# A change to a kernel

A Trainium2 kernel in raw Bass. Each change is traced through the code before it is run; then its result is given, and at the end why.

## The inputs

From the reference program:

~~~python
kernel_name = 'mk_xattn_ffn_d1_seqx_r8_88a702'
~~~

The reference program's inputs, by name, type and shape:

~~~text
x: float32 [1, 1024, 128]
ctx_1024: float32 [1, 6404, 128]
L0_xattn_Wq: float32 [128, 128]
L0_xattn_bq: float32 [128]
L0_xattn_Wk: float32 [128, 128]
L0_xattn_bk: float32 [128]
L0_xattn_Wv: float32 [128, 128]
L0_xattn_bv: float32 [128]
L0_xattn_Wo: float32 [128, 128]
L0_xattn_bo: float32 [128]
L0_ffn_ln1_w: float32 [128]
L0_ffn_ln1_b: float32 [128]
L0_ffn_ln2_w: float32 [128]
L0_ffn_ln2_b: float32 [128]
L0_ffn_Wqkv: float32 [128, 384]
L0_ffn_bqkv: float32 [384]
L0_ffn_Wo: float32 [128, 128]
L0_ffn_bo: float32 [128]
L0_ffn_gate_W: float32 [128, 8]
L0_ffn_fc1_w: float32 [8, 512, 128]
L0_ffn_fc1_b: float32 [8, 512]
L0_ffn_fc2_w: float32 [8, 128, 512]
L0_ffn_fc2_b: float32 [8, 128]
~~~

## The kernel

This version passes the check below. Parts that the changes do not touch are left out, as marked.

~~~python
from contextlib import ExitStack
import numpy as np
import concourse.bass as bass
from concourse import mybir
F32 = mybir.dt.float32
BF16 = mybir.dt.bfloat16
U32 = mybir.dt.uint32
ALU = mybir.AluOpType
ACT = mybir.ActivationFunctionType
AX = mybir.AxisListType
P = 128
D = 128
H, HD = 16, 8
N = 1024
NB = N // P
SK = 6404
KT = SK // P
TAIL = SK - KT * P
SKP = KT * P + 32
HG = 4
NG = H // HG
QH = 512
NHALF = N // QH
UNITS = NG * NHALF
QB = QH // P
PARTS = 3
PROD = PARTS * PARTS * HD
ROWS1 = 96
ROWS2 = ROWS1 + PARTS
VC = HD + 1
STEP = 3
TURNS = (KT - 2) // STEP
MCH = TURNS + 1
MK = SK // MCH
MW = SK - (MCH - 1) * MK
CW = 512
CHUNKS = -(-SK // CW)
KRING = 5
VG = -(-KT // 4)
E, F, FC = 8, 512, 4
SCALE = float(np.float32(1.0) / np.sqrt(np.float32(HD)))
EPS = 1e-5
TILES = HG * QB
SLOTS = 4
AHEAD = 2
SPU = 1 + HG * KT
APU = 1 + KT
ORDER = ((0, "max", 1, "max", 2, "max", "values", "max", 3, "max"),
         (0, "max", 1, "max", 2, "max", "values", "max", 3, "max"),
         (0, "max", 1, "max", "max", 2, "max", "values", "max", 3, "max"))
ORDER_LAST = ((0, 1, 2, 3, "values"),) * STEP
assert MW <= 512 and SPU % 3 == 0 and TURNS * STEP == KT - 2
assert TILES % SLOTS == 0 and sum(o.count("max") for o in ORDER) == TILES
ACT_TURNS = ((0, 3), (3, 5), (5, TURNS))
PE_TURNS = ((0, 1), (1, 2), (2, 6), (6, 7), (7, TURNS))
def with_output(step):
    return 1 if 2 <= step < UNITS else 0
def first_use(step):
    n = AHEAD
    for s in range(step):
        n += TILES * MCH + with_output(s) + 1 - (AHEAD if s == UNITS - 1 else 0)
    return n
def loop_use(step):
    return first_use(step) + with_output(step) + TILES - AHEAD
def tile_use(u, t):
    if t < AHEAD:
        return t if u == 0 else maxima_use(u - 1) - AHEAD + t
    return first_use(u) + t - AHEAD if t < 2 * AHEAD else loop_use(u) - TILES + t
def maxima_use(step):
    return first_use(step + 1) - 1
def output_use(u):
    return first_use(u + 2) + AHEAD if u + 2 < UNITS else first_use(UNITS) + u + 2 - UNITS
def kts2(half):
    return (half + 1) * QB
def cols2(half, kt):
    return max(0, kt - half * QB) * P
def order2():
    HANDOVER = 200
    pe = lambda columns, passes=1: passes * columns / 2.4
    vector = lambda columns: 65 + columns / 0.96
    scalar = lambda columns: 190 + columns / 1.2 - 140
    side = []
    for u in range(UNITS):
        side += [("max", u, t) for t in range(HG * QB)]
        side.insert(len(side) - (HG * QB - AHEAD if u else 0), ("rows", u - 1, 0)) if u else None
    side.append(("rows", UNITS - 1, 0))
    main = [(w, u, x) for u in range(UNITS) for kt in range(kts2(u % NHALF) + 1)
            for w, x in ([("score", (kt, h)) for h in range(HG)] if kt < kts2(u % NHALF) else [])
            + ([("values", kt - 1)] if kt else [])]
    items, now, dve, act = [], 0.0, 0.0, 0.0
    slot, scores = [0.0, 0.0], [0.0] * 3
    ready, exps, oa, outs = {}, {}, {}, []
    while side or main:
        starts = []
        free = slot[0]
        if outs and main[:1] != [] and oa[outs[0]] <= now or outs and not main:
            starts.append((max(now, free, oa[outs[0]]) - 1, 0, ("out", outs[0], 0)))
        if side:
            w, u, t = side[0]
            after = ready["parts", u] if w == "rows" else 0.0
            starts.append((max(now, free, after), 1, side[0]))
        if main:
            w, u, x = main[0]
            half = u % NHALF
            if w == "score" and ("rows", u) in ready:
                starts.append((max(now, scores[0], ready["rows", u]), 2, main[0]))
            if w == "values":
                starts.append((max(now, exps[u, x]), 2, main[0]))
        start, _, item = min(starts)
        items.append(item)
        w, u, x = item
        half = u % NHALF
        start = max(start, now)
        if w in ("max", "rows", "out"):
            if w == "max":
                columns = (half * QB + x % QB + 1) * P
                now = start + pe(columns + P)
                dve = max(dve, now + HANDOVER) + vector(columns)
                if x == HG * QB - 1:
                    ready["parts", u] = dve + 1600
            if w == "rows":
                now = start + pe(QH, 2)
                dve = max(dve, now + HANDOVER) + vector(QH)
                act = max(act, now + HANDOVER) + (HG - 1) * scalar(QH)
                ready["rows", u] = max(act, dve) + HANDOVER
            if w == "out":
                now = start + pe(QH, 4)
                dve = max(dve, now + HANDOVER) + 600
                outs.pop(0)
            slot = [slot[1], (max(dve, act) if w == "rows" else dve) + HANDOVER]
            if w != "out":
                side.pop(0)
        else:
            main.pop(0)
            columns = QH - cols2(half, x[0] if w == "score" else x)
            if w == "score":
                now = start + pe(columns + P * (x[0] >= half * QB))
                act = max(act, now + HANDOVER) + scalar(columns)
                scores = scores[1:] + [act + HANDOVER]
                exps[u, x[0]] = act + HANDOVER
            else:
                now = start + pe(columns, 4) + 60
                if x == kts2(half) - 1:
                    act = max(act, now + HANDOVER) + scalar(QH)
                    oa[u] = act + HANDOVER
                    outs.append(u)
    return items + [("out", u, 0) for u in outs]
ITEMS2 = order2()
SLOTTED2 = [x for x in ITEMS2 if x[0] in ("max", "rows", "out")]
USE2 = {x: n for n, x in enumerate(SLOTTED2)}
def build(nc, A):
    ctx = ExitStack()
    with ctx:
        def sb(name, shape, dt=F32):
            return ctx.enter_context(nc.sbuf_tensor(name, shape, dt))
        def sem(name):
            return ctx.enter_context(nc.semaphore(name))
        ps = ctx.enter_context(nc.psum_tensor("ps", [P, 8, 512], F32))
        ACC = 7
        score_bank = lambda n: 4 + n % 3
        LAST_RING = [4, 5, 6, output_use(UNITS - 1) % SLOTS]
        WAY_A, WAY_B = [b for b in range(SLOTS) if b not in (output_use(UNITS - 1) % SLOTS,
                                                             output_use(UNITS - 2) % SLOTS)]
        WAY_C = output_use(UNITS - 2) % SLOTS
        unit_bank = lambda u, n: LAST_RING[n % len(LAST_RING)] if u == UNITS - 1 else score_bank(n)
        kparts = nc.dram_tensor("kparts", [PARTS, P, SKP], BF16, kind="Internal").ap()
        qparts = nc.dram_tensor("qparts", [PARTS, P, N], BF16, kind="Internal").ap()
        k2parts = nc.dram_tensor("k2parts", [PARTS, P, N], BF16, kind="Internal").ap()
        q2parts = nc.dram_tensor("q2parts", [PARTS, P, N], BF16, kind="Internal").ap()
        KS = sb("KS", [P, 2, HG * SKP], BF16)
        keys = [KS[:, p, :].rearrange("r (h n) -> r h n", h=HG) for p in range(2)]
        ctxT = KS[:, 1, 0:2 * SK].bitcast(F32)
        flat = KS[:, :, :].rearrange("r a n -> r (a n)")
        q2s = [flat[:, a:a + H * QH].rearrange("r (h n) -> r h n", h=H) for a in (0, 2 * H * QH)]
        k2s = [flat[:, a:a + H * QH].rearrange("r (h n) -> r h n", h=H) for a in (H * QH, HG * SKP)]
        w0 = HG * SKP + H * QH
        fc1 = flat[:, w0:w0 + 2 * E * F].bitcast(F32).rearrange("d (e f) -> d e f", e=E)
        fc2 = flat[:, w0 + 2 * E * F:w0 + 4 * E * F].bitcast(F32).rearrange(
            "f (e c d) -> f e c d", e=E, c=FC)
        QU = sb("QU", [P, 3, HG, QH], BF16)
        V = sb("V", [P, KT, H, VC])
        V2 = V[:, 0:NB, :, :]
        VTAIL = sb("VTAIL", [P, NG, P])
        VST = sb("VST", [P, STEP, HG, 32])
        PR = sb("PR", [P, STEP, HG, QH])
        PRf = PR[:, :, :, :].rearrange("k a h q -> k (a h q)")
        PTAIL = sb("PTAIL", [P, QH])
        OA = sb("OA", [P, QH])
        OX = sb("OX", [P, NB, D])
        X = sb("X", [P, NB, D])
        Z = sb("Z", [P, NB, D])
        NX = sb("NX", [P, NB, D])
        XT = sb("XT", [P, N])
        PM = sb("PM", [P, HG, QB, MCH])
        C32 = sb("C32", [P, HG, QB])
        C3 = sb("C3", [P, HG, QB, PARTS], BF16)
        RD = sb("RD", [P, QB, HG])
        st = sb("st", [P, NB, 6])
        mv = sb("mv", [P, NB, 2])
        ve = sb("ve", [P, NB])
        sd = sb("sd", [P, NB])
        rs = sb("rs", [P, NB])
        nt = sb("nt", [P, NB])
        ident = sb("ident", [P, P])
        identb = sb("identb", [P, P], BF16)
        maskk = sb("maskk", [P, P], BF16)
        maskq = sb("maskq", [P, P], BF16)
        iota = sb("iota", [P, E])
        sel = sb("sel", [PARTS * E, E, P], BF16)
        wq, wk, wv, wo, wo2 = (sb(n, [P, D]) for n in ("wq", "wk", "wv", "wo", "wo2"))
        wqkv = sb("wqkv", [P, 3 * D])
        gw = sb("gw", [P, E])
        cols = sb("cols", [P, 4])
        b1c = sb("b1c", [P, E * FC])
        fc2b = sb("fc2b", [E, D])
        rows = {n: sb("r_" + n, [P, D]) for n in ("bv", "bo", "l1w", "l1b", "l2w", "l2b", "bv2", "bo2")}
        top = sb("top", [P, NB, E])
        topi = sb("topi", [P, NB, E], U32)
        topf = sb("topf", [P, NB, 2])
        gts = sb("gts", [P, 4, NB])
        dg = sb("dg", [P, 2, NB, E])
        dg3 = sb("dg3", [P, NB, PARTS, E], BF16)
        dgr = sb("dgr", [P, NB, E])
        QUf = QU[:, :, :, :].rearrange("r a h n -> r (a h n)")
        gT = QUf[0:E, 0:2 * N].bitcast(F32)
        gT3 = QUf[0:PARTS * E, 2 * N:3 * N]
        kr = PRf[:, 0:KRING * CW].rearrange("p (a n) -> p a n", a=KRING)
        qf = PRf[:, KRING * CW:KRING * CW + N]
        qr = PRf[:, KRING * CW + N:KRING * CW + 2 * N]
        s0 = KRING * CW + 2 * N
        q3 = PRf[:, s0:s0 + PARTS * N // 2].bitcast(BF16).rearrange("p (j n) -> p j n", j=PARTS)
        K3 = KS[:, 1, 2 * SK:2 * SK + KRING * PARTS * CW].rearrange("p (a j n) -> p a j n", a=KRING, j=PARTS)
        def split_place(half, k):
            place = PRf if half else flat[:, 2 * H * QH:HG * SKP].bitcast(F32)
            a = k * (2 * QH + PARTS * QH // 2)
            return (place[:, a:a + QH], place[:, a + QH:a + 2 * QH],
                    place[:, a + 2 * QH:a + 2 * QH + PARTS * QH // 2].bitcast(BF16).rearrange(
                        "p (j n) -> p j n", j=PARTS))
        splits = [[split_place(half, k) for k in range(2)] for half in range(NHALF)]
        half_blocks = [slice(half * QB, (half + 1) * QB) for half in range(NHALF)]
        ctx_in = [sem(f"ctx_in{c}") for c in range(CHUNKS)]
        names = """x_in wkv_in wq_in par_in const_in late_in pad_in
            kstored0 kstored1 kstored2 kstored3 kstored4 rows_in0 rows_in1 qstored keys_in0 keys_in1 qu_in0 qu_in1 qu_in2 zrows_in
            k_proj k_p1 k_r1 k_p2 k_p3 v_proj v_out ones_set
            ln_var ln_sqrt xn_ready xt_psum xt_ready q_proj q_f32 q_p1 q_r1 q_p2 q_p3
            p1_ready p1_free max_parts shift_rows shift_rows2 shift2_rows s_ready exp_done av_done acc_copied
            vst_ready ox_ready chain
            ot_psum ot_ready y_ready nx_ready nxt_psum nxt_ready q2_proj k2_proj v2_proj
            q2_f32 q2_p1 q2_r1 q2_p2 q2_p3 k2_f32 k2_p1 k2_r1 k2_p2 k2_p3 v2_out
            q2stored k2stored q2_in k2_in moe_in k2r_free
            o2t_psum o2t_ready y2_ready n2_ready n2t_psum n2t_ready gl_ready gate_d gate_e
            dg_ready gt_psum gt_ready h_psum h_gelu g_psum h_gated h_used yt_copied
            yo_psum out_ready out_done""".split()
        S = {n: sem(n) for n in names}
        kstored = [S[f"kstored{a}"] for a in range(KRING)]
        keys_in = [S["keys_in0"], S["keys_in1"]]
        qu_in = [S["qu_in0"], S["qu_in1"], S["qu_in2"]]
        cwidth = lambda c: min(CW, SK - c * CW)
        PLAN = [("xt", 0), ("v", 0), ("qf", 0), ("v", 1), ("q1", 0), ("v", 2), ("q2", 0)]
        PLAN += [("v", n) for n in range(3, VG)] + [("vt", 0)]
        BASE1 = output_use(UNITS - 1) + 1 + SLOTS - 2
        READY2 = 1 - (SLOTS - 2)
        SBASE2 = [SPU * UNITS]
        ABASE2 = [APU * UNITS]
        for u in range(UNITS):
            SBASE2.append(SBASE2[-1] + HG * kts2(u % NHALF))
            ABASE2.append(ABASE2[-1] + kts2(u % NHALF))
        block = ctx.enter_context(nc.Block())
        @block.sync
        def _(sp):
            def put(dst, src, s):
                sp.dma_start(dst, src).then_inc(s, 16)
            put(X[:, :, :], A["x"].rearrange("a (b p) d -> p (a b) d", p=P), S["x_in"])
            put(wk[:, :], A["Wk"], S["wkv_in"])
            put(cols[:, :], A["cols"], S["wkv_in"])
            for c in range(CHUNKS):
                a, w = c * CW, cwidth(c)
                put(ctxT[:, a:a + w], A["ctxT"][:, a:a + w], ctx_in[c])
                if c == 3:
                    put(ident[:, :], A["ident"], S["const_in"])
                    put(wq[:, :], A["Wq"], S["wq_in"])
                    put(wv[:, :], A["Wv"], S["wq_in"])
                    put(rows["bv"][:, :], A["bv"].to_broadcast([P, D]), S["wq_in"])
            put(kparts[:, :, SK:SKP], A["zeros"].rearrange("j p n -> j p n"), S["pad_in"])
            put(identb[:, :], A["identb"], S["const_in"])
            def stage_queries(u):
                g, half = divmod(u, NHALF)
                src = qparts[:, :, half * QH:(half + 1) * QH].rearrange("j (h d) n -> j d h n", d=HD)
                for j in range(PARTS):
                    for i in range(PARTS):
                        r = (PARTS * j + i) * HD
                        put(QU[r:r + HD, u % 3, :, :], src[i, :, g * HG:(g + 1) * HG, :], qu_in[u % 3])
            def stage_keys(g, parts=range(PARTS)):
                src = kparts.rearrange("j (h d) n -> j d h n", d=HD)
                for j in parts:
                    for i in range(PARTS):
                        r = (PARTS * j + i) * HD
                        put(keys[g % 2][r:r + HD, :, :], src[j, :, g * HG:(g + 1) * HG, :], keys_in[g % 2])
            for c in range(CHUNKS):
                sp.wait_ge(S["k_p3"], c + 1)
                a, w = c * CW, cwidth(c)
                put(kparts[:, :, a:a + w].rearrange("j p n -> p j n"), K3[:, c % KRING, :, 0:w], kstored[c % KRING])
            for r in range(KRING):
                sp.wait_ge(kstored[r], 16 * len(range(r, CHUNKS, KRING)))
            sp.wait_ge(S["pad_in"], 16)
            stage_keys(0, [0])
            sp.wait_ge(S["q_p3"], 1)
            put(qparts.rearrange("j p n -> p j n"), q3, S["qstored"])
            stage_keys(0, [1, 2])
            sp.wait_ge(S["qstored"], 16)
            stage_queries(0)
            put(keys[0][PROD:ROWS2, :, :], A["padrows"][:, None, :].to_broadcast([ROWS2 - PROD, HG, SKP]),
                S["rows_in0"])
            put(QU[PROD:ROWS1, :, :, :].rearrange("r a h n -> r (a h n)"), A["zrows"], S["zrows_in"])
            stage_queries(1)
            stage_queries(2)
            for n in ("bo", "l1w", "l1b", "l2w", "l2b", "bv2", "bo2"):
                put(rows[n][:, :], A[n].to_broadcast([P, D]), S["late_in"])
            for dst, n in ((wo, "Wo"), (wo2, "Wo2"), (wqkv, "Wqkv"), (gw, "gw"), (b1c, "b1c"), (fc2b, "fc2b"),
                           (maskk, "maskk"), (maskq, "maskq"), (iota, "iota")):
                put(dst[:, :], A[n], S["late_in"])
            put(sel[:, :, :], A["sel"], S["late_in"])
            sp.wait_ge(S["av_done"], 1)
            put(keys[1][PROD:ROWS2, :, :], A["padrows"][:, None, :].to_broadcast([ROWS2 - PROD, HG, SKP]),
                S["rows_in1"])
            stage_keys(1)
            def fixed_rows(dst, name, a, b, s):
                put(dst[a:b, :, :], A[name][:, None, 0:QH].to_broadcast([b - a, H, QH]), s)
            def rows_of(half):
                fixed_rows(q2s[half], "zrows", PROD, ROWS1, S["q2_in"])
                fixed_rows(k2s[half], "padrows", PROD, ROWS2, S["k2_in"])
            def stage_half(half):
                n = slice(half * QH, (half + 1) * QH)
                for k, (t, parts) in enumerate((("q2", q2parts), ("k2", k2parts))):
                    sp.wait_ge(S[t + "_p3"], half + 1)
                    put(parts[:, :, n].rearrange("j p n -> p j n"), splits[half][k][2], S[t + "stored"])
                for k, (t, parts, dst) in enumerate((("q2", q2parts, q2s), ("k2", k2parts, k2s))):
                    sp.wait_ge(S[t + "stored"], 16 * (half + 1))
                    src = parts[:, :, n].rearrange("j (h d) n -> j d h n", d=HD)
                    for j in range(PARTS):
                        for i in range(PARTS):
                            r = (PARTS * j + i) * HD
                            put(dst[half][r:r + HD, :, :], src[j if k else i], S[t + "_in"])
            for u in range(UNITS):
                sp.wait_ge(S["av_done"], 1 + APU * (u + 1))
                if u + 3 < UNITS:
                    stage_queries(u + 3)
                if u % NHALF == NHALF - 1 and u // NHALF + 2 < NG:
                    stage_keys(u // NHALF + 2)
                if u == UNITS - 3:
                    rows_of(0)
                if u == UNITS - 2:
                    stage_half(0)
                    fixed_rows(q2s[1], "zrows", PROD, ROWS1, S["q2_in"])
            fixed_rows(k2s[1], "padrows", PROD, ROWS2, S["k2_in"])
            stage_half(1)
            put(fc1, A["fc1T"], S["moe_in"])
            put(fc2, A["fc2T"], S["moe_in"])
            for half in range(NHALF):
                sp.wait_ge(S["out_ready"], half + 1)
                put(A["out"].rearrange("a (b p) d -> p (a b) d", p=P)[:, half * QB:(half + 1) * QB, :],
                    NX[:, half * QB:(half + 1) * QB, :], S["out_done"])
            sp.wait_ge(S["out_done"], 16 * NHALF)
        @block.gpsimd
        def _(pool):
            pool.memset(V[:, :, :, HD:VC], 1.0).then_inc(S["ones_set"], 1)
            pool.memset(VTAIL[:, :, :], 0.0).then_inc(S["ones_set"], 1)
            pool.memset(VST[:, :, :, :], 0.0).then_inc(S["ones_set"], 1)
            pool.wait_ge(S["ones_set"], 3)
            for h in range(HG):
                pool.memset(VTAIL[32 * h:32 * h + TAIL, :, 32 * h + HD:32 * h + VC], 1.0).then_inc(S["ones_set"], 1)
            pool.wait_ge(S["ones_set"], 3 + HG)
            pool.wait_ge(S["v_out"], VG)
            def stage(u, kt, slot):
                if u or not (isinstance(kt, int) and kt < STEP):
                    pool.wait_ge(S["av_done"], APU * u + kt - 1)
                g = u // NHALF
                pool.tensor_copy(VST[:, slot, :, 0:VC], V[:, bass.ds(kt, 1), g * HG:(g + 1) * HG, :]
                                 .rearrange("k a h c -> k (a h) c")).then_inc(S["vst_ready"], 1)
            for u in range(UNITS):
                stage(u, 0, 0)
                stage(u, 1, 1)
                with pool.Fori(0, TURNS) as i:
                    for j in range(STEP):
                        stage(u, i * STEP + (j + 2), (j + 2) % STEP)
        @block.scalar
        def _(act):
            def ln_sqrt(n, blocks=slice(0, NB)):
                act.wait_ge(S["ln_var"], n)
                act.activation(sd[:, blocks], ve[:, blocks], ACT.Sqrt).then_inc(S["ln_sqrt"], 1)
            act.wait_ge(S["wkv_in"], 32)
            ln_sqrt(1)
            for c in range(CHUNKS + 1):
                if c < CHUNKS:
                    w = cwidth(c)
                    act.wait_ge(S["k_proj"], c + 1)
                    if c >= KRING:
                        act.wait_ge(kstored[c % KRING], 16 * (c // KRING))
                    act.activation(K3[:, c % KRING, 0, 0:w], ps[:, score_bank(c), 0:w], ACT.Identity,
                                   bias=cols[:, 1:2]).then_inc(S["k_p1"], 1)
                if c >= 1:
                    b, w = (c - 1) % KRING, cwidth(c - 1)
                    act.wait_ge(S["k_r1"], c)
                    act.activation(K3[:, b, 1, 0:w], kr[:, b, 0:w], ACT.Copy).then_inc(S["k_p2"], 1)
            for kind, c in PLAN:
                for half in range(NHALF):
                    q = slice(half * QH, (half + 1) * QH)
                    if kind == "q1":
                        act.wait_ge(S["q_f32"], half + 1)
                        act.activation(q3[:, 0, q], qf[:, q], ACT.Copy).then_inc(S["q_p1"], 1)
                    if kind == "q2":
                        act.wait_ge(S["q_r1"], half + 1)
                        act.activation(q3[:, 1, q], qr[:, q], ACT.Copy).then_inc(S["q_p2"], 1)
            def exp_tile(n, dst, src):
                act.wait_ge(S["s_ready"], n + 1)
                act.activation(dst, src, ACT.Exp).then_inc(S["exp_done"], 1)
            def exp_keys(u, kt, at):
                if u or not (isinstance(kt, int) and kt < STEP):
                    act.wait_ge(S["av_done"], APU * u + kt - 1)
                for h in range(HG):
                    first = isinstance(kt, int) and kt == 0
                    n = h if first else 1 + HG * kt + h
                    bank = unit_bank(u, h if first else 1 + HG * at + h)
                    exp_tile(SPU * u + n, PR[:, at % STEP, h, :], ps[:, bank, :])
            def shift_rows(u, dst, bank):
                for h in (0, 1):
                    act.activation(dst[:, h, :], ps[32 * h:32 * h + PARTS, bank, :], ACT.Copy)\
                       .then_inc(S["shift_rows"], 1)
            for step in range(UNITS + 1):
                u = step - 1
                if u >= 0:
                    exp_keys(u, 0, 0)
                    if u:
                        act.wait_ge(S["av_done"], 1 + APU * u)
                    exp_tile(SPU * u + HG, PTAIL[:, :], ps[:, unit_bank(u, HG), :])
                    exp_keys(u, 1, 1)
                    for begin, end in ACT_TURNS if u == UNITS - 1 else ((0, TURNS),):
                        if begin:
                            ln_sqrt(2 if begin == ACT_TURNS[1][0] else 3, half_blocks[0])
                        with act.Fori(begin, end) as i:
                            for j in range(STEP):
                                exp_keys(u, i * STEP + (j + 2), j + 2)
                if step < UNITS:
                    n = maxima_use(step)
                    act.wait_ge(S["p1_ready"], n + 1)
                    shift_rows(step, QU[ROWS1:ROWS2, step % 3, :, :], n % SLOTS)
                if u >= 0:
                    act.wait_ge(S["av_done"], 1 + APU * (u + 1))
                    if u:
                        act.wait_ge(S["p1_free"], output_use(u - 1) + 1 + SLOTS)
                    act.activation(OA[:, :], ps[:, ACC, :], ACT.Copy).then_inc(S["acc_copied"], 1)
            ln_sqrt(4, half_blocks[1])
            ln_sqrt(5, half_blocks[1])
            for part, after in ((0, "_f32"), (1, "_r1")):
                for k, t in enumerate(("q2", "k2")):
                    f, r, parts = splits[1][k]
                    act.wait_ge(S[t + after], 2 - part)
                    act.activation(parts[:, part, :], r if part else f, ACT.Copy).then_inc(S[t + f"_p{part + 1}"], 1)
            for what, u, x in ITEMS2:
                g, half = divmod(u, NHALF)
                if what == "score":
                    kt, h = x
                    a = ABASE2[u] + kt
                    if h == 0:
                        act.wait_ge(S["av_done"], a - STEP + 2)
                    if u == 0 and kt == 0 and h == 0:
                        act.wait_ge(S["q2stored"], 32)
                        act.wait_ge(S["k2stored"], 32)
                    c0 = cols2(half, kt)
                    n = SBASE2[u] + HG * kt + h
                    exp_tile(n, PR[:, a % STEP, h, c0:QH], ps[:, score_bank(n), c0:QH])
                if what == "values" and x == kts2(half) - 1:
                    act.wait_ge(S["av_done"], 1 + ABASE2[u + 1])
                    if u:
                        act.wait_ge(S["p1_free"], BASE1 + USE2["out", u - 1, 0] + 1 + 2)
                    act.activation(OA[:, :], ps[:, ACC, :], ACT.Copy).then_inc(S["acc_copied"], 1)
                if what == "rows":
                    n = BASE1 + USE2[what, u, x]
                    act.wait_ge(S["p1_ready"], n + READY2)
                    for h in range(HG - 1):
                        act.activation(q2s[half][ROWS1:ROWS2, g * HG + h, :],
                                       ps[32 * h:32 * h + PARTS, 2 * (n % 2), :], ACT.Copy)\
                           .then_inc(S["shift2_rows"], 1)
            act.wait_ge(S["o2t_psum"], 2)
            act.activation(XT[:, QH:N], ps[:, 1, :], ACT.Copy).then_inc(S["o2t_ready"], 1)
            ln_sqrt(6)
            act.wait_ge(S["n2t_psum"], 2)
            act.activation(XT[:, QH:N], ps[:, 5, :], ACT.Copy).then_inc(S["n2t_ready"], 1)
            act.wait_ge(S["gate_d"], 1)
            act.activation(gts[:, 1, :], gts[:, 0, :], ACT.Exp).then_inc(S["gate_e"], 1)
            for m in range(NHALF * E * FC):
                e, c = (m // FC) % E, m % FC
                act.wait_ge(S["h_psum"], m + 1)
                if m >= 4:
                    act.wait_ge(S["h_gated"], m - 3)
                act.activation(PRf[:, (m % 4) * QH:(m % 4 + 1) * QH], ps[:, m % 4, :], ACT.Gelu,
                               bias=b1c[:, e * FC + c:e * FC + c + 1]).then_inc(S["h_gelu"], 1)
            for half in range(NHALF):
                act.wait_ge(S["h_used"], (half + 1) * E * FC)
                act.activation(XT[:, half * QH:(half + 1) * QH], ps[:, 6 + half, :], ACT.Copy)\
                   .then_inc(S["yt_copied"], 1)
        @block.vector
        def _(dve):
            chained = [0]
            maxima_out = [0]
            def link(ins):
                chained[0] += 1
                ins.then_inc(S["chain"], 1)
                dve.wait_ge(S["chain"], chained[0])
            lns = [0]
            def layernorm(src, dst, last, blocks=slice(0, NB)):
                bs = range(blocks.start, blocks.stop)
                for b in bs:
                    i = dve.bn_stats(st[:, b, :], src[:, b, :])
                link(i)
                for b in bs:
                    i = dve.bn_aggr(mv[:, b, :], st[:, b, :])
                link(i)
                lns[0] += 1
                v, r, t = ve[:, blocks], rs[:, blocks], nt[:, blocks]
                dve.tensor_scalar(v, mv[:, blocks, 1], EPS, None, ALU.add).then_inc(S["ln_var"], 1)
                dve.wait_ge(S["ln_sqrt"], lns[0])
                link(dve.reciprocal(r, sd[:, blocks]))
                link(dve.tensor_tensor(t, r, r, ALU.mult))
                link(dve.tensor_tensor(t, t, v, ALU.mult))
                link(dve.tensor_scalar(t, t, -0.5, 1.5, ALU.mult, ALU.add))
                link(dve.tensor_tensor(r, r, t, ALU.mult))
                for b in bs:
                    i = dve.tensor_scalar(dst[:, b, :], src[:, b, :], mv[:, b, 0:1], rs[:, b:b + 1],
                                          ALU.subtract, ALU.mult)
                last(i)
            def over_rows(dst, in0, row, op, blocks=slice(0, NB)):
                n = blocks.stop - blocks.start
                return dve.tensor_tensor(dst[:, blocks, :], in0[:, blocks, :],
                                         row[:, None, :].to_broadcast([P, n, D]), op)
            dve.wait_ge(S["x_in"], 16)
            layernorm(X, NX, lambda i: i.then_inc(S["xn_ready"], 1))
            vb = rows["bv"][:, :].rearrange("p (h d) -> p h d", d=HD)
            dve.wait_ge(S["wkv_in"], 32)
            for c in range(CHUNKS + 1):
                if c < CHUNKS:
                    b, w = c % KRING, cwidth(c)
                    dve.wait_ge(S["k_p1"], c + 1)
                    if c >= KRING:
                        dve.wait_ge(S["k_p3"], c - KRING + 1)
                    dve.scalar_tensor_tensor(out=kr[:, b, 0:w], in0=ps[:, score_bank(c), 0:w], scalar=cols[:, 1:2],
                                             in1=K3[:, b, 0, 0:w], op0=ALU.add, op1=ALU.subtract)\
                       .then_inc(S["k_r1"], 1)
                if c >= 1:
                    b, w = (c - 1) % KRING, cwidth(c - 1)
                    dve.wait_ge(S["k_p2"], c)
                    dve.tensor_tensor(K3[:, b, 2, 0:w], kr[:, b, 0:w], K3[:, b, 1, 0:w],
                                      ALU.subtract).then_inc(S["k_p3"], 1)
            for kind, c in PLAN:
                for half in range(NHALF):
                    q = slice(half * QH, (half + 1) * QH)
                    if kind == "xt":
                        dve.wait_ge(S["xt_psum"], half + 1)
                        dve.tensor_copy(XT[:, q], ps[:, half, :]).then_inc(S["xt_ready"], 1)
                    if kind == "qf":
                        dve.wait_ge(S["q_proj"], half + 1)
                        dve.tensor_scalar(qf[:, q], ps[:, 2 + half, :], cols[:, 0:1], SCALE,
                                          ALU.add, ALU.mult).then_inc(S["q_f32"], 1)
                    if kind == "q1":
                        dve.wait_ge(S["q_p1"], half + 1)
                        dve.tensor_tensor(qr[:, q], qf[:, q], q3[:, 0, q], ALU.subtract).then_inc(S["q_r1"], 1)
                if kind == "q2":
                    dve.wait_ge(S["q_p2"], NHALF)
                    dve.tensor_tensor(q3[:, 2, :], qr, q3[:, 1, :], ALU.subtract).then_inc(S["q_p3"], 1)
                if kind == "v":
                    n = min(4, KT - 4 * c)
                    dve.wait_ge(S["v_proj"], c + 1)
                    dve.wait_ge(S["wq_in"], 48)
                    dve.tensor_tensor(V[:, 4 * c:4 * c + n, :, 0:HD],
                                      ps[:, score_bank(CHUNKS + c), 0:n * D].rearrange("p (t h d) -> p t h d", t=n, d=HD),
                                      vb[:, None, :, :].to_broadcast([P, n, H, HD]), ALU.add)\
                       .then_inc(S["v_out"], 1)
                if kind == "vt":
                    dve.wait_ge(S["av_done"], 1)
                    dve.wait_ge(S["ones_set"], 3 + HG)
                    for h in range(HG):
                        r = slice(32 * h, 32 * h + TAIL)
                        i = dve.tensor_tensor(
                            VTAIL[r, :, 32 * h:32 * h + HD],
                            ps[r, SLOTS - 1, 0:D].rearrange("p (g h d) -> p g h d", g=NG, d=HD)[:, :, h, :],
                            vb[r, :, :].rearrange("p (g h) d -> p g h d", g=NG)[:, :, h, :], ALU.add)
                        i.then_inc(S["p1_free"], 1)
            def negated_maxima_parts(partial):
                if partial is not None:
                    link(dve.tensor_reduce(C32[:, :, :], partial, AX.X, ALU.max, negate=True))
                for part in range(PARTS - 1):
                    link(dve.tensor_copy(C3[:, :, :, part], C32[:, :, :]))
                    link(dve.tensor_tensor(C32[:, :, :], C32[:, :, :], C3[:, :, :, part], ALU.subtract))
                dve.tensor_copy(C3[:, :, :, PARTS - 1], C32[:, :, :]).then_inc(S["max_parts"], 1)
                maxima_out[0] += 1
                dve.wait_ge(S["max_parts"], maxima_out[0])
            def negated_maxima_rows(dst, bank, n):
                dve.wait_ge(S["p1_ready"], n)
                dve.tensor_copy(dst[:, 2, :], ps[64:64 + PARTS, bank, :]).then_inc(S["shift_rows2"], 1)
                dve.tensor_copy(dst[:, 3, :], ps[96:96 + PARTS, bank, :]).then_inc(S["p1_free"], 1)
            def normalise(g, half, bank, n):
                dve.wait_ge(S["p1_ready"], n)
                t = ps[:, bank, :].rearrange("p (b h c) -> p b h c", b=QB, c=32)
                link(dve.reciprocal(RD[:, :, :], t[:, :, :, HD]))
                o = OX[:, half * QB:(half + 1) * QB, g * HG * HD:(g + 1) * HG * HD]
                dve.tensor_tensor(o.rearrange("p b (h d) -> p b h d", d=HD), t[:, :, :, 0:HD],
                                  RD[:, :, :, None].to_broadcast([P, QB, HG, HD]), ALU.mult)\
                   .then_inc(S["p1_free"], 1)
            def reduce_tile(n, t, bank, at):
                h, qb = divmod(t, QB)
                dve.wait_ge(S["p1_ready"], n + 1)
                dve.tensor_reduce(PM[:, h, qb, at], ps[:, bank, 0:MW], AX.X, ALU.max).then_inc(S["p1_free"], 1)
            def reduce_first(u, tiles):
                for t in tiles:
                    n = tile_use(u, t)
                    reduce_tile(n, t, n % SLOTS, slice(0, 1))
            reduce_first(0, range(AHEAD))
            for step in range(UNITS):
                reduce_first(step, range(AHEAD, 2 * AHEAD))
                if with_output(step):
                    n = output_use(step - 2)
                    normalise(*divmod(step - 2, NHALF), n % SLOTS, n + 1)
                reduce_first(step, range(2 * AHEAD, TILES))
                n0 = loop_use(step)
                with dve.Fori(0, TURNS) as i:
                    for t in range(TILES):
                        reduce_tile(n0 + TILES * i + t, t, (n0 + t) % SLOTS, bass.ds(i + 1, 1))
                dve.wait_ge(S["p1_free"], n0 + TILES * TURNS + SLOTS)
                negated_maxima_parts(PM[:, :, :, :])
                if step < UNITS - 1:
                    reduce_first(step + 1, range(AHEAD))
                n = maxima_use(step)
                negated_maxima_rows(QU[ROWS1:ROWS2, step % 3, :, :], n % SLOTS, n + 1)
            v2b = rows["bv2"][:, :].rearrange("p (h d) -> p h d", d=HD)
            dve.wait_ge(S["late_in"], 16 * 17)
            for half in range(NHALF):
                n = output_use(UNITS - 2 + half)
                normalise(NG - 1, half, n % SLOTS, n + 1)
                blocks = half_blocks[half]
                columns = slice(half * QH, (half + 1) * QH)
# ... lines 641 to 654 left out
                dve.wait_ge(S["q2_proj"], half + 1)
                dve.tensor_scalar(fq, ps[:, WAY_B, :], cols[:, 2:3], SCALE, ALU.add, ALU.mult)\
                   .then_inc(S["q2_f32"], 1)
                dve.wait_ge(S["k2_proj"], half + 1)
                dve.tensor_scalar(fk, ps[:, WAY_A, :], cols[:, 3:4], None, ALU.add).then_inc(S["k2_f32"], 1)
                if half == 0:
                    dve.wait_ge(S["q2_f32"], 1)
# ... lines 662 to 756 left out
        def _(pe):
            def transposes(src, banks, ready):
                for half, bank in enumerate(banks):
                    for b in range(QB):
                        i = pe.transpose(ps[:, bank, b * P:(b + 1) * P], src[:, half * QB + b, :], ident[:, :])
                    i.then_inc(ready, 1)
# ... lines 763 to 796 left out
            def fill(n):
                pe.wait_ge(S["p1_free"], n + 1)
            def max_tile(u, n, t, bank, k0):
                h, qb = divmod(t, QB)
                fill(n)
                pe.matmul(ps[:, bank, 0:MW], QU[0:PROD, u % 3, h, qb * P:(qb + 1) * P],
                          keys[(u // NHALF) % 2][0:PROD, h, bass.ds(k0, MW)],
                          start=True, stop=True).then_inc(S["p1_ready"], 1)
            def score_tile(u, kt, h, bank):
                k = h if isinstance(kt, int) and kt == 0 else 1 + HG * kt + h
                n = SPU * u + k
                if u == UNITS - 1:
                    first = isinstance(k, int) and k < len(LAST_RING)
                    pe.wait_ge(S["exp_done"], SPU * u if first else n - len(LAST_RING) + 1)
                elif not isinstance(n, int) or n >= 3:
                    pe.wait_ge(S["exp_done"], n - 2)
                pe.matmul(ps[:, bank, :], keys[(u // NHALF) % 2][0:ROWS2, h, bass.ds(kt * P, P)],
                          QU[0:ROWS2, u % 3, h, :], start=True, stop=True).then_inc(S["s_ready"], 1)
            def values(u, kt, slot):
                first = isinstance(kt, int) and kt == 0
                pe.wait_ge(S["exp_done"], SPU * u + (HG if first else 1 + HG * (kt + 1)))
                pe.wait_ge(S["vst_ready"], KT * u + kt + 1)
                if first and u:
                    pe.wait_ge(S["acc_copied"], u)
                for h in range(HG):
                    i = pe.matmul(ps[32 * h:32 * h + 32, ACC, :], VST[:, slot, h, :],
                                  PR[:, slot, h, :], start=first, stop=False, skip_group_check=True,
                                  tile_position=(0, 32 * h))
                i.then_inc(S["av_done"], 1)
                return i
            def maxima_rows(n, bank):
                fill(n)
                for h in range(HG):
                    for b in range(QB):
                        i = pe.matmul(ps[32 * h:32 * h + PARTS, bank, b * P:(b + 1) * P],
                                      C3[:, h, b, :], identb[:, :], start=True, stop=True,
                                      tile_position=(0, 32 * h))
                i.then_inc(S["p1_ready"], 1)
            def output_blocks(n, bank, copies):
                pe.wait_ge(S["acc_copied"], copies)
                fill(n)
                for b in range(QB):
                    i = pe.transpose(ps[:, bank, b * P:(b + 1) * P], OA[:, b * P:(b + 1) * P], ident[:, :])
                i.then_inc(S["p1_ready"], 1)
            def transpose_output(half):
                if half == 0:
                    pe.wait_ge(S["late_in"], 16 * 17)
                pe.wait_ge(S["p1_free"], output_use(UNITS - 2 + half) + 1 + SLOTS)
                for b in range(QB):
                    i = pe.transpose(ps[:, WAY_A, b * P:(b + 1) * P], OX[:, half * QB + b, :], ident[:, :])
                i.then_inc(S["ot_psum"], 1)
            def project_output(half):
                pe.wait_ge(S["ot_ready"], half + 1)
                for b in range(QB):
                    t = half * QB + b
                    i = pe.matmul(ps[:, WAY_B, b * D:(b + 1) * D], XT[:, t * P:(t + 1) * P], wo[:, :],
                                  start=True, stop=True)
                i.then_inc(S["y_ready"], 1)
            def transpose_normalised(half):
                pe.wait_ge(S["nx_ready"], 2 * half + 2)
                for b in range(QB):
                    i = pe.transpose(ps[:, WAY_A, b * P:(b + 1) * P], NX[:, half * QB + b, :], ident[:, :])
                i.then_inc(S["nxt_psum"], 1)
            def project_qkv(half):
                pe.wait_ge(S["nxt_ready"], half + 1)
                columns = slice(half * QH, (half + 1) * QH)
                pe.matmul(ps[:, WAY_B, :], wqkv[:, 0:D], XT[:, columns], start=True, stop=True)\
                  .then_inc(S["q2_proj"], 1)
                pe.matmul(ps[:, WAY_A, :], wqkv[:, D:2 * D], XT[:, columns], start=True, stop=True)\
                  .then_inc(S["k2_proj"], 1)
                for b in range(QB):
                    t = half * QB + b
                    i = pe.matmul(ps[:, WAY_C, b * D:(b + 1) * D], XT[:, t * P:(t + 1) * P], wqkv[:, 2 * D:3 * D],
                                  start=True, stop=True)
                i.then_inc(S["v2_proj"], 1)
            ON_THE_WAY = (transpose_output, project_output, transpose_normalised, project_qkv)
            pe.wait_ge(S["v_out"], VG)
            def first_tiles(u, *tiles):
                for t in tiles if u < UNITS else ():
                    n = tile_use(u, t)
                    max_tile(u, n, t, n % SLOTS, 0)
            def staged(u):
                g = u // NHALF
                pe.wait_ge(qu_in[u % 3], 16 * 9 * (u // 3 + 1))
                pe.wait_ge(keys_in[g % 2], 16 * 9 * (g // 2 + 1))
# ... lines 882 to 885 left out
                def score(kt, *heads):
                    for h in heads:
                        score_tile(u2, kt, h, unit_bank(u2, 1 + HG * kt + h))
# ... lines 889 to 1020 left out
            def up(m):
                half, e, c = m // (E * FC), (m // FC) % E, m % FC
                if m >= 4:
                    pe.wait_ge(S["h_gelu"], m - 3)
                pe.matmul(ps[:, m % 4, :], fc1[:, e, c * P:(c + 1) * P], XT[:, half * QH:(half + 1) * QH],
                          start=True, stop=True).then_inc(S["h_psum"], 1)
            def gate(k):
                half, e = divmod(k, E)
                if k >= 2:
                    pe.wait_ge(S["h_gated"], FC * (k - 1))
                pe.matmul(ps[:, 4 + k % 2, :], sel[:, e, :], gT3[:, half * QH:(half + 1) * QH],
                          start=True, stop=True).then_inc(S["g_psum"], 1)
# ... lines 1033 to 1044 left out
            MM = NHALF * E * FC
# ... lines 1046 to 1066 left out
def kernel(**inputs):
# ... lines 1068 to 1083 left out
    arrays = {
        "x": a["x"], "ctxT": np.ascontiguousarray(a["ctx_1024"][0].T),
        "Wq": xa("Wq"), "Wk": xa("Wk"), "Wv": xa("Wv"), "Wo": xa("Wo"), "Wqkv": f("Wqkv"), "Wo2": f("Wo"),
        "gw": f("gate_W"),
        "cols": np.concatenate([col(xa("bq")), col(xa("bk")), col(f("bqkv")[:D]), col(f("bqkv")[D:2 * D])], 1),
        "bv": row(xa("bv")), "bo": row(xa("bo")), "bv2": row(f("bqkv")[2 * D:]), "bo2": row(f("bo")),
        "l1w": row(f("ln1_w")), "l1b": row(f("ln1_b")), "l2w": row(f("ln2_w")), "l2b": row(f("ln2_b")),
# ... lines 1091 to 1095 left out
        "iota": np.tile(np.arange(E, dtype=np.float32), (P, 1)), "sel": sel,
# ... lines 1097 to 1100 left out
    dram = {n: nc.dram_tensor("in_" + n, v.shape, mybir.dt.from_np(v.dtype), kind="ExternalInput").ap()
            for n, v in arrays.items()}
    dram["out"] = nc.dram_tensor("out", (1, N, D), F32, kind="ExternalOutput").ap()
# ... lines 1104 to 1107 left out
~~~

## The check

Each version is built for the chip and then run in the instruction-level simulator with its race detector on. The run must end, and the outputs must be finite and agree with the reference within bounds. A version can fail by a data race, a semaphore race, a deadlock, NaN or inf, wrong values, a read of memory that it has not written, or a refusal by the build. The simulator fills memory that was never written with NaN and refuses most reads of bytes that still belong to an earlier tile.

## Change 1, to the kernel above

~~~diff
--- before.py
+++ after.py
@@ -194,6 +194,7 @@
         PM = sb("PM", [P, HG, QB, MCH])
         C32 = sb("C32", [P, HG, QB])
         C3 = sb("C3", [P, HG, QB, PARTS], BF16)
+        exp_warm = sb("exp_warm", [P, 1])
         RD = sb("RD", [P, QB, HG])
         st = sb("st", [P, NB, 6])
         mv = sb("mv", [P, NB, 2])
@@ -437,6 +438,7 @@
                     for begin, end in ACT_TURNS if u == UNITS - 1 else ((0, TURNS),):
                         if begin:
                             ln_sqrt(2 if begin == ACT_TURNS[1][0] else 3, half_blocks[0])
+                            act.activation(exp_warm[:, :], sd[:, 0:1], ACT.Exp)
                         with act.Fori(begin, end) as i:
                             for j in range(STEP):
                                 exp_keys(u, i * STEP + (j + 2), j + 2)
~~~

### Trace

1. The diff, in order.
- Hunk 1 allocates `exp_warm`, SBUF [P, 1] F32, 4 bytes per partition, between `C3` and `RD`.
- Hunk 2 adds `act.activation(exp_warm[:, :], sd[:, 0:1], ACT.Exp)` to the scalar stream, after `ln_sqrt(...)` and inside `if begin:`. It reads `sd` column 0 and writes `exp_warm`. It touches no semaphore and no PSUM bank.

2. Space is tight, so it is added up in bytes per partition.
- KS 2·4·6432·2 = 102912, QU 12288, V 28800, VTAIL 2048, VST 1536, PR 24576: 172160.
- PTAIL and OA 4096, OX/X/Z/NX 16384, XT 4096, PM 4·4·17·4 = 1088: 197824.
- C32, C3, RD 224; st, mv 256; ve, sd, rs, nt 128; ident 512; three bf16 squares 768; iota 32; sel 2048: 201792.
- Five weights 2560, wqkv 1536, gw 32, cols 16, b1c 128, fc2b 512, rows 4096: 210672.
- top 256, topi 256, topf 64, gts 128, dg 512, dg3 384, dgr 256: 212528.

The usable space is about 212,800, which leaves about 300. `exp_warm` takes 4 bytes, or 32 if padded; `cols` would then grow by 16. The sum stays below the limit.

3. Are the operands legal? Both are F32 in SBUF on 128 partitions, at 4-byte multiples, with immediate scale and bias. ScalarE reads and writes SBUF, and Exp is already used in `exp_tile`. Nothing is refused here.

4. When does the new line run? `ACT_TURNS = ((0, 3), (3, 5), (5, TURNS))` with TURNS = 48/3 = 16, only for `u == UNITS - 1`, where UNITS = 4·2 = 8, so u = 7. At (0, 3) `begin` is 0 and the line is skipped. At (3, 5) it follows `ln_sqrt(2, half_blocks[0])`; at (5, 16) it follows `ln_sqrt(3, half_blocks[0])`. That makes two executions, both outside the `Fori` bodies. For u = 0..6 the only range is (0, 16), so it never runs.

5. Are the bytes it reads initialised? `half_blocks[0]` is 0:4, so `act.activation(sd[:, blocks], ve[:, blocks], ACT.Sqrt)` writes columns 0..3, column 0 among them. The very first `ln_sqrt(1)` covered all eight columns long before. This is no read of unwritten memory. The value is exp of a standard deviation, and nothing printed reads `exp_warm`, so an output cannot take it up.

6. What orders the Exp's read after the Sqrt's write? The stream at the first trip is:
- `act.wait_ge(S["ln_var"], 2)`
- `act.activation(sd[:, 0:4], ve[:, 0:4], ACT.Sqrt).then_inc(S["ln_sqrt"], 1)`
- `act.activation(exp_warm[:, :], sd[:, 0:1], ACT.Exp)`

The Sqrt increments `ln_sqrt` to 2 on completion. The printed waiter on that is the vector engine's `dve.wait_ge(S["ln_sqrt"], lns[0])`. The scalar queue does not wait on it, and no wait of any kind sits between the two activations. The second trip is the same with value 3.

7. Could queue order on ScalarE close that? The queue is strict FIFO, but that gives issue order. The Trainium skill's VectorE page says a same-engine read-after-write with no semaphore between is not safe, and names a ScalarE accumulator output read stale by the next op's `scale`. It does not measure this exact ScalarE pair (main output to main input). The exposed latency between instructions concerns timing and is no stated visibility fence. The kernel itself orders such pairs: `link` increments `chain` and waits on it between dependent vector ops, and the pool waits `ones_set` >= 3 before it rewrites VTAIL. Nothing here does that job, so the read of `sd[:, 0:1]` is unordered with the write just issued.

8. The other new pairs. The second write of `exp_warm` comes after two loop turns, whose `exp_keys` waits on `av_done` depend on later exponentials finishing on PE's side, so it lies far behind the first. The next writer of `sd` column 0, `ln_sqrt(3)`, likewise comes turns later. Vector reads of `sd` beside the Exp's read are read against read.

9. Can the added line hang or disturb counts? It neither waits nor increments, so `exp_done` and `s_ready` numbering stays intact. Any table load is placed by the build. No deadlock or semaphore race follows.

10. Weighing: space, legality, initialisation and counts all hold. One fault remains and it is on every schedule: `sd[:, 0:1]` is read right behind its own engine's Sqrt with no semaphore wait between. The values would stay harmless, so the race detector is what should stop this version. The forecast is a data race on `sd`; the doubt is whether the detector counts a ScalarE pair as ordered by its queue.

Verdict before the run: it fails with a data race (chance of passing: 10 in 100).

### Result

The version failed with a data race.

~~~text
RaceCondition: Single-core race (core 0)
READ(sd) without proper synchronization with prior op WRITE(sd) which is Activation instruction #1507, but this READ is only synchronized with Activation instructions through #1502.
Prior Instruction I-1642 : ACT Activation wait:S[ln_var]>=2 out=[dt.float32@sd_set:[[8, 128], [1, 4]]] in=[dt.float32@ve_set:[[8, 128], [1, 4]], 0, 1, 0] func=ActivationFunctionType.Sqrt  update:S[ln_sqrt]++1
Current Instruction I-1643 : ACT Activation out=[dt.float32@exp_warm_set:[[1, 128], [1, 1]]] in=[dt.float32@sd_set:[[8, 128], [1, 1]], 0, 1, 0] func=ActivationFunctionType.Exp 
~~~

## Trying a fix

Steps 6 and 7 found this. I-1642, with S[ln_var]>=2, is the Sqrt of `ln_sqrt(2, half_blocks[0])`; I-1643 is the first `exp_warm` Exp. Sqrt #1507 lies past the synchronized #1502. A wait on `ln_sqrt`, at 2 and at 3, orders both trips.

~~~diff
--- before.py
+++ after.py
@@ -439,4 +439,5 @@
                         if begin:
                             ln_sqrt(2 if begin == ACT_TURNS[1][0] else 3, half_blocks[0])
+                            act.wait_ge(S["ln_sqrt"], 2 if begin == ACT_TURNS[1][0] else 3)
                             act.activation(exp_warm[:, :], sd[:, 0:1], ACT.Exp)
                         with act.Fori(begin, end) as i:
~~~

Each Sqrt raises `ln_sqrt` on completion to the count now waited for, so the Exp reads finished bytes. The wait cannot hang, since its increment comes from the preceding instruction; the next increment follows the wait in the scalar stream. No space is added. The second write of `exp_warm` and the next Sqrt over `sd` column 0 rest on `av_done` waits in the turns between. That small risk leaves a pass likely. Chance of passing: 92 in 100.

The patched version passed the check.

The pass confirms that a wait on `ln_sqrt`, at 2 and at 3, orders both reads of `sd`, and that the later write of `exp_warm` and the next Sqrt raise no race; the patched version was not run on a chip. The patch cures the fault. It keeps both Exp lines and gives up only the overlap of each with the Sqrt before it.

## Why change 1 failed

The rule that decides comes from the message: being earlier on the same queue does not synchronise a read with a write. In the passing kernel the printed reader of the Sqrt's output is the vector engine, behind `dve.wait_ge(S["ln_sqrt"], lns[0])`.

On a chip a stale `sd` value could reach only `exp_warm`, which nothing printed reads, so no output would be expected to change; this is not run.

The trace in hindsight. The forecast before the change was run was right. Steps 6 and 7 decided it and hold, and TURNS = 16 and u = 7 recount correctly. The result settles the doubt left in step 10: the detector does not treat a ScalarE pair as ordered by its queue. The patched version's pass also supports steps 2, 3 and 8, since it keeps `exp_warm`, its size and its two writes.

To carry over. When an instruction is added right behind another on the scalar or vector engine, check whether it reads what that one writes; without an explicit drain between them, or a wait between them that can pass only once the write has completed, the pair is a race, even if the result is thrown away. Either add such a wait, most simply on the writer's own semaphore, or take a dummy operand from data whose arrival the engine has already waited for.
